# Re-plan of the step order and PSUM bank ring in a fused attention and FFN layer: projections, FFN filler between score steps, and weight-split timing

A Trainium2 kernel in raw Bass, reviewed for correctness before it was run.

## The reference

~~~python
import numpy as np
import jax
import jax.numpy as jnp
def _softmax(x, axis=-1):
    return jax.nn.softmax(x, axis=axis)
def _gelu(x):
    return jax.nn.gelu(x, approximate=True)
def _silu(x):
    return jax.nn.silu(x)
def _sigmoid(x):
    return jax.nn.sigmoid(x)
def _layernorm(x, axis=-1, eps=1e-05):
    m = jnp.mean(x, axis=axis, keepdims=True)
    v = jnp.var(x, axis=axis, keepdims=True)
    return (x - m) / jnp.sqrt(v + eps)
def _scatter_add(tgt, idx, src, axis=0):
    return tgt.at[idx].add(src)
def _segment_sum(src, seg, n):
    return jax.ops.segment_sum(src, seg, n)
kernel_name = 'mk_recurrent_d1_jaxref_r8_d03f1b'
def setup_inputs(seed: int=0):
    np.random.seed(seed)
    _w = jnp.asarray
    def _L0_attn_setup():
        import jax, jax.numpy as jnp
        import numpy as np
        B, SQ, H = (2, 256, 256)
        NH = 16
        HN = H // NH
        key = jax.random.key(seed)
        ks = jax.random.split(key, 6)
        query = jax.random.normal(ks[0], (B, SQ, H), dtype=jnp.float32)
        k_in = jax.random.normal(ks[1], (B, SQ, H), dtype=jnp.float32)
        v_in = jax.random.normal(ks[2], (B, SQ, H), dtype=jnp.float32)
        Wqkv = jax.random.normal(ks[3], (3 * H, H), dtype=jnp.float32) * (1.0 / np.sqrt(H))
        Wproj = jax.random.normal(ks[4], (H, H), dtype=jnp.float32) * (1.0 / np.sqrt(H))
        bproj = jnp.zeros((H,), dtype=jnp.float32)
        return {'query': query, 'key': k_in, 'value': v_in, 'Wqkv': Wqkv, 'Wproj': Wproj, 'bproj': bproj}
    _L0_attn_in = _L0_attn_setup()
    def _L0_ffn_setup():
        import jax, jax.numpy as jnp
        import numpy as np
        L, N, E, H, K = (256, 8, 256, 1024, 8)
        key = jax.random.key(seed)
        ks = jax.random.split(key, 6)
        return {'x': jax.random.normal(ks[0], (L, N, E), dtype=jnp.float32), 'proj1': jax.random.normal(ks[1], (H, E), dtype=jnp.float32) * 0.02, 'proj1_bias': jax.random.normal(ks[2], (H,), dtype=jnp.float32) * 0.02, 'proj2': jax.random.normal(ks[3], (E, H), dtype=jnp.float32) * 0.02, 'proj2_bias': jax.random.normal(ks[4], (E,), dtype=jnp.float32) * 0.02, 'gate_w': jax.random.normal(ks[5], (E, K), dtype=jnp.float32)}
    _L0_ffn_in = _L0_ffn_setup()
    _d = {'L0_attn_query': _L0_attn_in['query'], 'L0_attn_key': _L0_attn_in['key'], 'L0_attn_value': _L0_attn_in['value'], 'L0_attn_Wqkv': _L0_attn_in['Wqkv'], 'L0_attn_Wproj': _L0_attn_in['Wproj'], 'L0_attn_bproj': _L0_attn_in['bproj'], 'L0_ffn_proj1': _L0_ffn_in['proj1'], 'L0_ffn_proj1_bias': _L0_ffn_in['proj1_bias'], 'L0_ffn_proj2': _L0_ffn_in['proj2'], 'L0_ffn_proj2_bias': _L0_ffn_in['proj2_bias'], 'L0_ffn_gate_w': _L0_ffn_in['gate_w']}
    _x0 = _d['L0_attn_query']
    _d['L0_attn_query'] = jax.random.normal(jax.random.fold_in(jax.random.key(seed), 1), (4, 256, 256), dtype=_x0.dtype)
    del _x0
    return _d
def reference(L0_attn_query, L0_attn_key, L0_attn_value, L0_attn_Wqkv, L0_attn_Wproj, L0_attn_bproj, L0_ffn_proj1, L0_ffn_proj1_bias, L0_ffn_proj2, L0_ffn_proj2_bias, L0_ffn_gate_w):
    def _L0_attn_ref(query, key, value, Wqkv, Wproj, bproj):
        import jax, jax.numpy as jnp
        import numpy as np
        B, SQ, H = (2, 256, 256)
        NH = 16
        HN = H // NH
        b, sq, h = query.shape
        nh, hn = (NH, HN)
        norm = 1.0 / jnp.sqrt(jnp.asarray(hn, query.dtype))
        x = jnp.transpose(query, (1, 0, 2)).reshape(sq * b, h)
        mixed = x @ Wqkv.T
        mixed = mixed.reshape(sq, b, nh, 3, hn)
        q = mixed[..., 0, :]
        k = mixed[..., 1, :]
        v = mixed[..., 2, :]
        q = q.reshape(sq, b * nh, hn).transpose(1, 0, 2)
        k = k.reshape(sq, b * nh, hn).transpose(1, 0, 2)
        v = v.reshape(sq, b * nh, hn).transpose(1, 0, 2)
        attn = jnp.einsum('gqd,gkd->gqk', q, k) * norm
        attn = jax.nn.softmax(attn, axis=-1)
        ctx = jnp.einsum('gqk,gkd->gqd', attn, v)
        ctx = ctx.reshape(nh, b, sq, hn)
        ctx = jnp.transpose(ctx, (2, 1, 0, 3)).reshape(sq * b, h)
        out = ctx @ Wproj.T + bproj
        out = out.reshape(sq, b, h)
        return jnp.transpose(out, (1, 0, 2))
    def _L0_ffn_ref(x, proj1, proj1_bias, proj2, proj2_bias, gate_w):
        import jax, jax.numpy as jnp
        import numpy as np
        L, N, E, H, K = (256, 8, 256, 1024, 8)
        dst = jnp.argmax(jnp.einsum('lne,ek->lnk', x, gate_w), axis=-1)
        h = jax.nn.gelu(jnp.einsum('lne,he->lnh', x, proj1) + proj1_bias, approximate=False)
        out = jnp.einsum('lnh,eh->lne', h, proj2) + proj2_bias
        del dst
        return out
    x = L0_attn_query
    xn = _layernorm(x, axis=-1)
    s = _L0_attn_ref(xn, L0_attn_key, L0_attn_value, L0_attn_Wqkv, L0_attn_Wproj, L0_attn_bproj)
    g = _silu(_L0_ffn_ref(xn, L0_ffn_proj1, L0_ffn_proj1_bias, L0_ffn_proj2, L0_ffn_proj2_bias, L0_ffn_gate_w))
    x = x + s * g
    return x
_drawn_inputs = setup_inputs
def setup_inputs(seed=0):
    import zlib
    import numpy as np
    out = dict(_drawn_inputs(seed))
    spreads = {'L0_attn_bproj': (0.0, 2.0)}
    factors = {'L0_attn_Wqkv': 6.253,
     'L0_attn_Wproj': 6.218,
     'L0_ffn_proj1': 5.661,
     'L0_ffn_proj1_bias': 8.0,
     'L0_ffn_proj2': 4.859,
     'L0_ffn_proj2_bias': 8.0}
    for name, (base, spread) in spreads.items():
        noise = np.random.default_rng([zlib.crc32(name.encode()), seed]).standard_normal(out[name].shape)
        drawn = base * np.exp(spread * noise) if base else spread * noise
        out[name] = jnp.asarray(drawn.astype(out[name].dtype))
    for name, factor in factors.items():
        out[name] = (out[name] * factor).astype(out[name].dtype)
    return out
~~~

## The kernel before

This version passed the check below.

~~~python
import concourse.bass as bass
from concourse import mybir
from contextlib import ExitStack
B, SQ, E = 4, 256, 256
NH, HN = 16, 16
F = 1024
P = 128
TOK = B * SQ
TT = TOK // P
HALF = TOK // 2
KC = E // P
FC = F // P
EPS = 1e-5
SCALE = HN ** -0.5
HP = NH // 2
GROUPS = B * 4
STK = 48
STM = STK + 2
WARM = 6
VW = HN + 1
PAIRS = [(j, b) for half in range(2) for j in range(HP // 2) for b in (2 * half, 2 * half + 1)]
def build_order():
    order = [("XT", 0), ("KEEP",), ("QA", 0), ("QA", 1), ("XT", 1), ("QA", 2), ("QA", 3)]
    order += [("QK", 0, i) for i in range(4)]
    order += [("XT", 2), ("V", 0, 0), ("XT", 3), ("V", 0, 1)] + [("QK", 1, i) for i in range(4)]
    order += [("F1", n) for n in range(FC)]
    order += [("V", 1, p) for p in range(2)]
    gaps = [[("F2", n, 2 * part), ("F2", n, 2 * part + 1)] for n in range(TT // 2) for part in range(2)]
    gaps += [[("F1", n)] for n in range(FC, 2 * FC)]
    for n, gap in enumerate(gaps):
        order += gap
        order += [("S", 2 * n), ("S", 2 * n + 1)]
        if n and PAIRS[n - 1][1] == B - 1:
            order.append(("MT", PAIRS[n - 1][0]))
    assert len(gaps) == len(PAIRS)
    ffn = [("F2", n, part) for n in range(TT // 2, TT) for part in range(4)]
    for g in range(GROUPS):
        j, b = divmod(g, B)
        order += [("ST", 2 * g), ("ST", 2 * g + 1)]
        if g >= 1:
            order.append(("PV", g - 1))
        order.append(ffn.pop(0))
        if g == 1:
            order.append(("MT", HP // 2 - 1))
        if b == 3:
            order.append(("TURN", 0, j))
        if b == 1 and j >= 1:
            order.append(("TURN", 1, j - 1))
        if b >= 2 and j >= 1:
            u = 2 * (j - 1) + b - 2
            order += [("PJ", u, 0), ("PJ", u, 1)]
        if g == GROUPS - 1:
            order.append(("GATE",))
    return order + [("PJ", 6, 0), ("PJ", 7, 0), ("PV", GROUPS - 1), ("TURN", 1, 3), ("PJ", 6, 1), ("PJ", 7, 1)]
def layer_kernel(nc, x, wqkv, w1, b1, w2, b2, wp, bp, out):
    f32, f32r = mybir.dt.float32, mybir.dt.float32r
    ALU, ACT, AX = mybir.AluOpType, mybir.ActivationFunctionType, mybir.AxisListType
    order = build_order()
    def steps(*kinds):
        return [s for s in order if s[0] in kinds]
    ctx = ExitStack()
    with ctx:
        def sem(name):
            return ctx.enter_context(nc.semaphore(name))
        slab = 53184
        arena = ctx.enter_context(nc.sbuf_tensor("arena", [P, slab], f32))
        base = nc.sbuf_base - slab * 4
        used = [0]
        def at(name, shape, dtype, where=None):
            size = 4
            for n in shape[1:]:
                size *= n
            if where is None:
                where = used[0]
                used[0] += (size + 31) // 32 * 32
                assert used[0] <= slab * 4, (name, used[0])
            return nc.alloc_sbuf_tensor_at(name, shape, dtype, offset=base + where)
        KB = 1024
        hT_at = used[0]
        hTh = at("hTh", [P, FC, HALF], f32r)
        hTl_at = used[0]
        hTl = at("hTl", [P, FC, HALF], f32r)
        hG = at("hG", [P, FC, HALF], f32, hTl_at)
        xs = at("xs", [P, TT, E], f32, hT_at)
        stage_at = used[0]
        stage = at("stage", [P, 2, 4, 2, HALF], f32r)
        PT = at("PT", [P, 4, 2, 2, SQ], f32, stage_at)
        ctxn = at("ctxn", [P, KC, SQ], f32, stage_at + 16 * KB)
        ctxT = at("ctxT", [P, KC, SQ], f32, stage_at + 18 * KB)
        wph = at("wph", [P, KC, E], f32r, stage_at + 20 * KB)
        wpl = at("wpl", [P, KC, E], f32r, stage_at + 22 * KB)
        cTh = at("cTh", [P, 2, KC, SQ], f32r, stage_at + 24 * KB)
        cTl = at("cTl", [P, 2, KC, SQ], f32r, stage_at + 28 * KB)
        qs = at("qs", [P, HP, TOK], f32r)
        ks = at("ks", [P, HP, TOK], f32r)
        xTh_at = used[0]
        xTh = at("xTh", [P, KC, TOK], f32r)
        xTl_at = used[0]
        xTl = at("xTl", [P, KC, TOK], f32r)
        xb = at("xb", [P, TT, E], f32, xTh_at)
        fin = at("fin", [P, 4, E], f32, xTl_at)
        bg = at("bg", [P, 2, E], f32, xTl_at + 4 * KB)
        w1h = at("w1h", [P, KC, F], f32r)
        w1l_at = used[0]
        w1l = at("w1l", [P, KC, F], f32r)
        w1_raw = at("w1_raw", [P, KC, F], f32, w1l_at)
        w2h = at("w2h", [P, FC, E], f32r)
        w2l_at = used[0]
        w2l = at("w2l", [P, FC, E], f32r)
        w2_raw = at("w2_raw", [P, FC, E], f32, w2l_at)
        wps = at("wps", [P, KC, E], f32)
        wq_at = used[0]
        wqh = at("wqh", [P, 3, KC, E], f32r)
        wql_at = used[0]
        wql = at("wql", [P, 3, KC, E], f32r)
        wqkv_raw = at("wqkv_raw", [P, 3, KC, E], f32, wql_at)
        gate = at("gate", [P, TT, E], f32, wq_at)
        yh = at("yh", [P, 2, E], f32, wq_at + 8 * KB)
        th = at("th", [P, 2, E], f32, wq_at + 10 * KB)
        VA = at("VA", [P, TT, NH, VW], f32)
        ident = at("ident", [P, P], f32)
        ones = at("ones", [2, SQ], f32)
        warm = at("warm", [P, HALF // 2], f32, stage_at + 28 * KB)
        cd = at("cd", [P, 2, SQ], f32)
        b1s = at("b1s", [P, FC], f32)
        b2s = at("b2s", [P, E], f32)
        bps = at("bps", [P, E], f32)
        stats = at("stats", [P, TT, 6], f32)
        mv = at("mv", [P, TT, 2], f32)
        veps = at("veps", [P, TT], f32)
        mhalf = at("mhalf", [P, TT], f32)
        rstd = at("rstd", [P, TT], f32)
        shift = at("shift", [P, 4], f32)
        negm = at("negm", [P, HP // 2, 2, 2, 2, B], f32)
        mm = at("mm", [2 * HP * 2, 2, 2, P], f32r)
        rc = at("rc", [P, 2, SQ // 32], f32)
        bank = ctx.enter_context(nc.psum_tensor("bank", [P, 8, HALF], f32))
        x_in = [sem(f"x_in{b}") for b in range(B)]
        wqkv_in = [sem(f"wqkv_in{c}") for c in range(3)]
        w1_in, w2_in, wp_in, bias_in = (sem(n) for n in ("w1_in", "w2_in", "wp_in", "bias_in"))
        x_again = sem("x_again")
        stored = [sem(f"stored{u}") for u in range(TT)]
        ident_set, ident_ready, ones_ready, va_ones, mhalf_set = (
            sem(n) for n in ("ident_set", "ident_ready", "ones_ready", "va_ones", "mhalf_set"))
        wqkv_hi, wqkv_lo, w1_hi, w1_lo, w2_hi, w2_lo = (
            sem(n) for n in ("wqkv_hi", "wqkv_lo", "w1_hi", "w1_lo", "w2_hi", "w2_lo"))
        stats_done, mv_done, veps_done, rstd_done, xn_done = (
            sem(n) for n in ("stats_done", "mv_done", "veps_done", "rstd_done", "xn_done"))
        shift_done = sem("shift_done")
        xt_made, xt_hi, xt_lo = sem("xt_made"), sem("xt_hi"), sem("xt_lo")
        qk_made, qk_hi, qk_lo = sem("qk_made"), sem("qk_hi"), sem("qk_lo")
        v_made, v_out, f1_made, gelu_done = sem("v_made"), sem("v_out"), sem("f1_made"), sem("gelu_done")
        h_hi, h_lo, warm_set = sem("h_hi"), sem("h_lo"), sem("warm_set")
        stacked = [sem(f"stacked{h}") for h in range(2)]
        ones_rows = sem("ones_rows")
        s_made, max_done, st_made, exp_done = sem("s_made"), sem("max_done"), sem("st_made"), sem("exp_done")
        mt_made, m_hi, m_lo = sem("mt_made"), sem("m_hi"), sem("m_lo")
        m_rows = [sem(f"m_rows{j}") for j in range(HP // 2)]
        pv_made, cd_out, rc_done, norm_done = (sem(n) for n in ("pv_made", "cd_out", "rc_done", "norm_done"))
        turned, ct_hi, ct_lo, wp_hi, wp_lo = (sem(n) for n in ("turned", "ct_hi", "ct_lo", "wp_hi", "wp_lo"))
        f2_made, b2_half, yh_done, th_done, gate_done, bg_done, xb_done = (
            sem(n) for n in ("f2_made", "b2_half", "yh_done", "th_done", "gate_done", "bg_done", "xb_done"))
        pj_made, gated, fin_done = sem("pj_made"), sem("gated"), sem("fin_done")
        first_s = order.index(("S", 0))
        ring = ("QK", "V", "F1", "MT")
        def banks():
            home, free, taken, turn, count = {}, {}, {}, 0, {}
            for n, s in enumerate(order):
                kind = s[0]
                if kind in ("GATE", "TURN", "KEEP") or (kind == "F2" and s[2] > 0) or (kind == "PJ" and s[2] > 0):
                    continue
                if kind == "QA":
                    home[s] = (4 + s[1],)
                    continue
                count[kind] = count.get(kind, 0) + 1
                if kind == "XT":
                    home[s] = (2 * (s[1] % 2), 2 * (s[1] % 2) + 1)
                elif kind in ("S", "ST"):
                    slot = s[1] % (3 if kind == "S" else 2)
                    home[s] = (2 * slot, 2 * slot + 1)
                elif kind == "PV":
                    home[s] = (4 + s[1] % 2,)
                elif (kind in ring and s != ("MT", HP // 2 - 1)) or (kind == "F2" and s[1] < TT // 2):
                    home[s] = (4 + turn % 4,) if n < first_s else (6 + turn % 2,)
                    turn += 1
                elif kind == "F2" or s[:2] == ("PJ", TT - 1):
                    home[s] = (6,)
                else:
                    home[s] = (7,)
                free[s] = list(dict.fromkeys(taken[k] for k in home[s] if k in taken))
                done = {"XT": xt_lo, "QK": qk_lo, "V": v_out, "F1": gelu_done, "F2": yh_done, "MT": m_lo, "S": max_done,
                        "ST": exp_done, "PV": cd_out, "PJ": gated}[kind]
                for k in home[s]:
                    taken[k] = (done, count[kind] * (KC if kind == "XT" else 1))
            return home, free
        home, free = banks()
        def bank_of(*s):
            return bank[:, home[s][0], :]
        def scores_of(*s):
            return bank[:, home[s][0]:home[s][0] + 2, :].rearrange("p a (q c) -> p a q c", q=2)
        block = ctx.enter_context(nc.Block())
        @block.sync
        def _(sp):
            x_t = x.rearrange("(b p t) e -> p b (t e)", p=P, t=2)
            out_t = out.rearrange("(b p t) e -> p b t e", p=P, t=2)
            for b in range(2):
                sp.dma_start(xs[:, 2 * b:2 * b + 2, :], x_t[:, b, :]).then_inc(x_in[b], 16)
            for c in range(2):
                sp.dma_start(wqkv_raw[:, c], wqkv[c]).then_inc(wqkv_in[c], 16)
            for b in range(2, B):
                sp.dma_start(xs[:, 2 * b:2 * b + 2, :], x_t[:, b, :]).then_inc(x_in[b], 16)
            sp.dma_start(wqkv_raw[:, 2], wqkv[2]).then_inc(wqkv_in[2], 16)
            sp.dma_start(w1_raw[:], w1).then_inc(w1_in, 16)
            sp.dma_start(w2_raw[:], w2).then_inc(w2_in, 16)
            sp.dma_start(b1s[:], b1).then_inc(bias_in, 16)
            sp.dma_start(b2s[:], b2.to_broadcast([P, E])).then_inc(bias_in, 16)
            sp.dma_start(bps[:], bp.to_broadcast([P, E])).then_inc(bias_in, 16)
            for m in range(4):
                for odd in range(2):
                    row, src = 32 * m + HN * odd, 4 * HN * odd + HN * m
                    sp.dma_start(wps[row:row + HN], wp[src:src + HN]).then_inc(wp_in, 16)
            sp.wait_ge(ones_ready, 1)
            for par in range(2):
                sp.dma_start(ks[64 * par + STK:64 * par + STM, :, :].bitcast(f32)
                             .rearrange("p h (b t) -> p (h b) t", t=SQ),
                             ones[0:2, None, :].to_broadcast([2, HP * B, SQ])).then_inc(ones_rows, 16)
            for h in range(2):
                cols = slice(h * HALF, (h + 1) * HALF)
                for i in range(4):
                    stack, parts = (qs, (0, 0, 1)) if i < 2 else (ks, (0, 1, 0))
                    sp.wait_ge(qk_hi, 4 * h + i + 1)
                    sp.wait_ge(qk_lo, 4 * h + i + 1)
                    for n, part in enumerate(parts):
                        row = 64 * (i % 2) + n
                        sp.dma_start(stack[row:row + STK:3, :, cols].bitcast(f32),
                                     stage[:, h, i, part, :].bitcast(f32)).then_inc(stacked[h], 16)
            for j in range(HP // 2):
                if j == 2:
                    sp.wait_ge(f1_made, 2 * FC)
                    sp.dma_start(xb[:].rearrange("p (b t) e -> p b (t e)", t=2), x_t).then_inc(x_again, 16)
                sp.wait_ge(m_hi, j + 1)
                sp.wait_ge(m_lo, j + 1)
                for qt in range(2):
                    for part in range(2):
                        rows = qs[STK + part:P:64, 2 * j:2 * j + 2, :].rearrange("a h (b q t) -> a (h b) q t", q=2, t=P)
                        sp.dma_start(rows[:, :, qt, :].bitcast(f32),
                                     mm[qt * NH:(qt + 1) * NH, j % 2, part, :].bitcast(f32)).then_inc(m_rows[j], 16)
            for u in range(TT):
                sp.wait_ge(fin_done, u + 1)
                sp.dma_start(out_t[:, u // 2, u % 2, :],
                             fin[:, u % 4, :]).then_inc(stored[u], 16)
            for u in range(TT):
                sp.wait_ge(stored[u], 16)
        @block.gpsimd
        def _(pool):
            nc.gpsimd.memset(mhalf[:], -0.5).then_inc(mhalf_set, 1)
            nc.gpsimd.memset(ident[:], 0.0).then_inc(ident_set, 1)
            pool.wait_ge(ident_set, 1)
            nc.gpsimd.affine_select(out=ident[:], in_=ident[:], compare_op=ALU.not_equal, fill=1.0, base=0,
                                    pattern=[[-1, P]], channel_multiplier=1).then_inc(ident_ready, 1)
            nc.gpsimd.memset(ones[:], 1.0).then_inc(ones_ready, 1)
            nc.gpsimd.memset(VA[:, :, :, HN:VW], 1.0).then_inc(va_ones, 1)
            def rsqrt(b):
                pool.wait_ge(veps_done, b + 1)
                nc.gpsimd.tensor_tensor(rstd[:, 2 * b:2 * b + 2], veps[:, 2 * b:2 * b + 2],
                                        mhalf[:, 2 * b:2 * b + 2], ALU.pow).then_inc(rstd_done, 1)
            pool.wait_ge(mhalf_set, 1)
            def low_wqkv(c):
                pool.wait_ge(wqkv_hi, c + 1)
                nc.gpsimd.tensor_tensor(wql[:, c], wqkv_raw[:, c], wqh[:, c].bitcast(f32),
                                        ALU.subtract).then_inc(wqkv_lo, 1)
            rsqrt(0)
            low_wqkv(0)
            rsqrt(1)
            low_wqkv(1)
            rsqrt(2)
            rsqrt(3)
            low_wqkv(2)
            for kc in range(KC):
                pool.wait_ge(w1_hi, kc + 1)
                nc.gpsimd.tensor_tensor(w1l[:, kc, :], w1_raw[:, kc, :], w1h[:, kc, :].bitcast(f32),
                                        ALU.subtract).then_inc(w1_lo, 1)
            for q in range(2):
                pool.wait_ge(w2_hi, q + 1)
                fs = slice(4 * q, 4 * q + 4)
                nc.gpsimd.tensor_tensor(w2l[:, fs, :], w2_raw[:, fs, :], w2h[:, fs, :].bitcast(f32),
                                        ALU.subtract).then_inc(w2_lo, 1)
            for n in range(2 * FC):
                pool.wait_ge(h_hi, n + 1)
                nc.gpsimd.tensor_tensor(hTl[:, n % FC, :], hG[:, n % FC, :], hTh[:, n % FC, :].bitcast(f32),
                                        ALU.subtract).then_inc(h_lo, 1)
            pool.wait_ge(wp_hi, 1)
            nc.gpsimd.tensor_tensor(wpl[:], wps[:], wph[:].bitcast(f32), ALU.subtract).then_inc(wp_lo, 1)
            pool.wait_ge(x_again, 16)
            pool.wait_ge(bias_in, 48)
            for u in range(TT):
                pool.wait_ge(gate_done, u + 1)
                if u >= 2:
                    pool.wait_ge(xb_done, u - 1)
                nc.gpsimd.tensor_tensor(bg[:, u % 2, :], gate[:, u, :], bps[:], ALU.mult).then_inc(bg_done, 1)
                pool.wait_ge(bg_done, u + 1)
                nc.gpsimd.tensor_tensor(xb[:, u, :], xb[:, u, :], bg[:, u % 2, :], ALU.add).then_inc(xb_done, 1)
        @block.scalar
        def _(act):
            act.wait_ge(warm_set, 1)
            nc.scalar.activation(rc[0:1, 0, 0:1], warm[0:1, 0:1], ACT.Gelu)
            def split_wqkv(c):
                act.wait_ge(wqkv_in[c], 16)
                nc.scalar.activation(wqh[:, c], wqkv_raw[:, c], ACT.Copy).then_inc(wqkv_hi, 1)
            def norm_apply(b):
                act.wait_ge(shift_done, b + 1)
                for t in (2 * b, 2 * b + 1):
                    nc.scalar.activation(xs[:, t, :], xs[:, t, :], ACT.Identity, scale=rstd[:, t:t + 1],
                                         bias=shift[:, t:t + 1]).then_inc(xn_done, 1)
            split_wqkv(0)
            norm_apply(0)
            split_wqkv(1)
            n_qk = n_v = n_f1 = n_mt = 0
            for s in order:
                if s[0] == "XT":
                    b = s[1]
                    act.wait_ge(xt_made, b + 1)
                    for kc in range(KC):
                        nc.scalar.activation(xTh[:, kc, b * SQ:(b + 1) * SQ], bank[:, home[("XT", b)][kc], 0:SQ],
                                             ACT.Copy).then_inc(xt_hi, 1)
                    if b == 0:
                        norm_apply(1)
                        split_wqkv(2)
                elif s[0] == "QK":
                    h, i = s[1:]
                    act.wait_ge(qk_made, n_qk + 1)
                    nc.scalar.activation(stage[:, h, i, 0, :], bank_of(*s), ACT.Copy,
                                         scale=SCALE if i < 2 else 1.0).then_inc(qk_hi, 1)
                    n_qk += 1
                    if n_qk in (2, 4):
                        act.wait_ge(w1_in, 16)
                        kc = n_qk // 2 - 1
                        nc.scalar.activation(w1h[:, kc, :], w1_raw[:, kc, :], ACT.Copy).then_inc(w1_hi, 1)
                    if n_qk == 8:
                        act.wait_ge(w2_in, 16)
                        for q in range(2):
                            fs = slice(4 * q, 4 * q + 4)
                            nc.scalar.activation(w2h[:, fs, :], w2_raw[:, fs, :], ACT.Copy).then_inc(w2_hi, 1)
                elif s[0] == "V":
                    h, p = s[1:]
                    act.wait_ge(v_made, n_v + 1)
                    tt = 4 * h + 2 * p
                    nc.scalar.activation(VA[:, tt:tt + 2, :, 0:HN],
                                         bank_of(*s).rearrange("p (t n d) -> p t n d", t=2, d=HN),
                                         ACT.Copy).then_inc(v_out, 1)
                    n_v += 1
                elif s[0] == "F1":
                    f = s[1] % FC
                    if n_f1 == 0:
                        act.wait_ge(bias_in, 48)
                        act.wait_ge(xt_made, B)
                    if n_f1 == FC:
                        act.wait_ge(f2_made, TT // 2)
                    act.wait_ge(f1_made, n_f1 + 1)
                    nc.scalar.activation(hG[:, f, :], bank_of(*s), ACT.Gelu,
                                         bias=b1s[:, f:f + 1]).then_inc(gelu_done, 1)
                    n_f1 += 1
                    act.wait_ge(gelu_done, n_f1)
                    nc.scalar.activation(hTh[:, f, :], hG[:, f, :], ACT.Copy).then_inc(h_hi, 1)
                elif s[0] == "MT":
                    if s[1] >= 2:
                        act.wait_ge(m_rows[s[1] - 2], 64)
                    act.wait_ge(mt_made, n_mt + 1)
                    nc.scalar.activation(mm[:, s[1] % 2, 0, :], bank_of(*s)[0:2 * HP * 2, 0:P], ACT.Copy).then_inc(m_hi, 1)
                    n_mt += 1
                elif s[0] == "ST":
                    w = s[1]
                    act.wait_ge(st_made, w + 1)
                    if w < 4:
                        act.wait_ge(stacked[0], 192)
                    if w >= 4:
                        act.wait_ge(pv_made, (w - 4) // 2 + 1)
                    nc.scalar.activation(PT[:, w % 4], scores_of(*s), ACT.Exp).then_inc(exp_done, 1)
                    if w == 4:
                        act.wait_ge(wp_in, 128)
                        act.wait_ge(stacked[1], 192)
                        nc.scalar.activation(wph[:], wps[:], ACT.Copy).then_inc(wp_hi, 1)
                elif s[0] == "F2" and s[2] == 3:
                    u = s[1]
                    act.wait_ge(yh_done, u + 1)
                    if u >= 2:
                        act.wait_ge(gate_done, u - 1)
                    nc.scalar.activation(th[:, u % 2, :], yh[:, u % 2, :], ACT.Tanh).then_inc(th_done, 1)
                elif s[0] == "TURN":
                    kc, j = s[1:]
                    act.wait_ge(turned, KC * j + kc + 1)
                    if j >= 2:
                        act.wait_ge(pj_made, 2 * (j - 1))
                    nc.scalar.activation(cTh[:, j % 2, kc, :], ctxT[:, kc, :], ACT.Copy).then_inc(ct_hi, 1)
        @block.vector
        def _(dve):
            def norm_stats(b):
                dve.wait_ge(x_in[b], 16)
                for t in (2 * b, 2 * b + 1):
                    nc.vector.bn_stats(stats[:, t, :], xs[:, t, :]).then_inc(stats_done, 1)
            def norm_shift(b):
                dve.wait_ge(rstd_done, b + 1)
                nc.vector.scalar_tensor_tensor(shift[:, 2 * b:2 * b + 2], mv[:, 2 * b:2 * b + 2, 0], -1.0,
                                               rstd[:, 2 * b:2 * b + 2], ALU.mult, ALU.mult).then_inc(shift_done, 1)
            def norm_eps(b):
                for t in (2 * b, 2 * b + 1):
                    dve.wait_ge(stats_done, t + 1)
                    nc.vector.bn_aggr(mv[:, t, :], stats[:, t, :]).then_inc(mv_done, 1)
                dve.wait_ge(mv_done, 2 * b + 2)
                nc.vector.tensor_scalar_add(veps[:, 2 * b:2 * b + 2], mv[:, 2 * b:2 * b + 2, 1],
                                            EPS).then_inc(veps_done, 1)
            def norm_apply(b):
                dve.wait_ge(rstd_done, b + 1)
                for t in (2 * b, 2 * b + 1):
                    nc.vector.tensor_scalar(xs[:, t, :], xs[:, t, :], mv[:, t, 0:1], rstd[:, t:t + 1],
                                            ALU.subtract, ALU.mult).then_inc(xn_done, 1)
            def finish_gate(u):
                dve.wait_ge(yh_done, u + 1)
                dve.wait_ge(th_done, u + 1)
                nc.vector.scalar_tensor_tensor(gate[:, u, :], th[:, u % 2, :], 1.0, yh[:, u % 2, :],
                                               ALU.add, ALU.mult).then_inc(gate_done, 1)
            nc.vector.memset(warm[:], 0.0).then_inc(warm_set, 1)
            norm_stats(0)
            norm_eps(0)
            norm_stats(1)
            norm_shift(0)
            norm_eps(1)
            norm_stats(2)
            norm_shift(1)
            n_qk = n_mt = 0
            for s in order:
                if s[0] == "XT":
                    b = s[1]
                    cols = slice(b * SQ, (b + 1) * SQ)
                    for kc in range(KC):
                        dve.wait_ge(xt_hi, KC * b + kc + 1)
                        nc.vector.tensor_tensor(xTl[:, kc, cols], bank[:, home[("XT", b)][kc], 0:SQ],
                                                xTh[:, kc, cols].bitcast(f32), ALU.subtract).then_inc(xt_lo, 1)
                    if b == 0:
                        norm_eps(2)
                        norm_stats(3)
                    if b == 1:
                        norm_eps(3)
                        norm_apply(2)
                elif s[0] == "QK":
                    h, i = s[1:]
                    dve.wait_ge(qk_hi, n_qk + 1)
                    nc.vector.scalar_tensor_tensor(stage[:, h, i, 1, :], bank_of(*s),
                                                   SCALE if i < 2 else 1.0, stage[:, h, i, 0, :].bitcast(f32),
                                                   ALU.mult, ALU.subtract).then_inc(qk_lo, 1)
                    n_qk += 1
                    if n_qk == 1:
                        norm_apply(3)
                elif s[0] == "S":
                    j, b = PAIRS[s[1] // 2]
                    dve.wait_ge(s_made, s[1] + 1)
                    nc.vector.tensor_reduce(negm[:, j, :, :, s[1] % 2, b].rearrange("p q a -> p a q"), scores_of(*s),
                                            axis=AX.X, op=ALU.max, negate=True).then_inc(max_done, 1)
                elif s[0] == "MT":
                    dve.wait_ge(m_hi, n_mt + 1)
                    nc.vector.tensor_tensor(mm[:, s[1] % 2, 1, :], bank_of(*s)[0:2 * HP * 2, 0:P],
                                            mm[:, s[1] % 2, 0, :].bitcast(f32), ALU.subtract).then_inc(m_lo, 1)
                    n_mt += 1
                elif s[0] == "PV":
                    g = s[1]
                    j, b = divmod(g, B)
                    kc, odd = divmod(b, 2)
                    dve.wait_ge(pv_made, g + 1)
                    if g == 0:
                        dve.wait_ge(stacked[1], 192)
                    if g >= 2:
                        dve.wait_ge(norm_done, g - 1)
                    nc.vector.transpose(cd[:, g % 2, :], bank_of(*s)[:, 0:SQ]).then_inc(cd_out, 1)
                    tv = cd[:, g % 2, :].rearrange("p (c r) -> p c r", r=32)
                    dve.wait_ge(cd_out, g + 1)
                    nc.vector.reciprocal(rc[:, g % 2], tv[:, :, HN]).then_inc(rc_done, 1)
                    dve.wait_ge(rc_done, g + 1)
                    if j >= 1:
                        dve.wait_ge(turned, KC * (j - 1) + kc + 1)
                    nc.vector.tensor_tensor(
                        ctxn[:, kc, :].rearrange("p (c r) -> p c r", r=32)[:, :, HN * odd:HN * (odd + 1)],
                        tv[:, :, 0:HN], rc[:, g % 2, :, None].to_broadcast([P, SQ // 32, HN]),
                        ALU.mult).then_inc(norm_done, 1)
                    if odd:
                        dve.wait_ge(norm_done, g + 1)
                        if j >= 1:
                            dve.wait_ge(ct_lo, KC * (j - 1) + kc + 1)
                        nc.vector.transpose(ctxT[:, kc, :], ctxn[:, kc, :]).then_inc(turned, 1)
                elif s[0] == "F2" and s[2] == 3:
                    u = s[1]
                    if u == 0:
                        dve.wait_ge(bias_in, 48)
                        nc.vector.tensor_scalar(b2s[:], b2s[:], 0.5, None, ALU.mult).then_inc(b2_half, 1)
                        dve.wait_ge(b2_half, 1)
                        dve.wait_ge(v_made, 4)
                    dve.wait_ge(f2_made, u + 1)
                    if u >= 2:
                        dve.wait_ge(gate_done, u - 1)
                    nc.vector.scalar_tensor_tensor(yh[:, u % 2, :], bank_of("F2", u, 0)[:, 0:E], 0.5, b2s[:],
                                                   ALU.mult, ALU.add).then_inc(yh_done, 1)
                    if u >= 1:
                        finish_gate(u - 1)
                elif s[0] == "GATE":
                    finish_gate(TT - 1)
                elif s[0] == "TURN":
                    kc, j = s[1:]
                    dve.wait_ge(ct_hi, KC * j + kc + 1)
                    nc.vector.tensor_tensor(cTl[:, j % 2, kc, :], ctxT[:, kc, :],
                                            cTh[:, j % 2, kc, :].bitcast(f32), ALU.subtract).then_inc(ct_lo, 1)
                elif s[0] == "PJ" and s[2] == KC - 1:
                    u = s[1]
                    dve.wait_ge(pj_made, u + 1)
                    dve.wait_ge(xb_done, u + 1)
                    if u >= 4:
                        dve.wait_ge(stored[u - 4], 16)
                    dst = fin[:, u % 4, :]
                    nc.vector.tensor_tensor(dst, bank_of("PJ", u, 0)[:, 0:E], gate[:, u, :], ALU.mult).then_inc(gated, 1)
                    dve.wait_ge(gated, u + 1)
                    nc.vector.tensor_tensor(dst, dst, xb[:, u, :], ALU.add).then_inc(fin_done, 1)
        @block.tensor
        def _(pe):
            def product(dst, lhs, rhs, chunks, first=True, last=True, rhs_hi=None, lhs_lo=None, rhs_lo=None,
                        passes=((0, 0), (1, 0), (0, 1))):
                todo = [(kc, a, b) for a, b in passes for kc in chunks]
                for n, (kc, a, b) in enumerate(todo):
                    if rhs_hi and (a, b) == (0, 0):
                        pe.wait_ge(rhs_hi[0], rhs_hi[1] + n + 1)
                    if rhs_lo and (a, b) == (0, 1):
                        pe.wait_ge(rhs_lo[0], rhs_lo[1] + n - 2 * len(chunks) + 1)
                    if lhs_lo and (a, b, kc) == (1, 0, chunks[0]):
                        pe.wait_ge(*lhs_lo)
                    m = nc.tensor.matmul(dst, lhs(kc, a), rhs(kc, b), start=first and n == 0,
                                         stop=last and n == len(todo) - 1)
                return m
            def wait_free(s):
                for done, value in free[s]:
                    pe.wait_ge(done, value)
            def warm_up():
                for _ in range(WARM):
                    nc.tensor.matmul(bank[:, 7, 0:HALF // 2], warm[:, 0:P], warm[:], start=True, stop=True)
            def project(s, at, width):
                i = s[2]
                cols = slice(at, at + width)
                seen = KC * (cols.stop // SQ - 1)
                return product(bank_of(*s)[:, at % HALF:at % HALF + width],
                               lambda kc, a: (wqh, wql)[a][:, i // 2, kc, (i % 2) * P:(i % 2 + 1) * P],
                               lambda kc, a: (xTh, xTl)[a][:, kc, cols], range(KC),
                               rhs_hi=(xt_hi, seen), lhs_lo=(wqkv_lo, i // 2 + 1), rhs_lo=(xt_lo, seen))
            pe.wait_ge(warm_set, 1)
            warm_up()
            pe.wait_ge(ident_ready, 1)
            for s in order:
                if s[0] == "XT":
                    b = s[1]
                    wait_free(s)
                    for t in range(2):
                        pe.wait_ge(xn_done, 2 * b + t + 1)
                        for kc in range(KC):
                            last = nc.tensor.transpose(bank[:, home[("XT", b)][kc], 0:SQ][:, t * P:(t + 1) * P],
                                                       xs[:, 2 * b + t, kc * P:(kc + 1) * P], ident[:])
                    last.then_inc(xt_made, 1)
                elif s[0] == "KEEP":
                    nc.tensor.matmul(bank[:, 7, 0:P], warm[:, 0:P], warm[:, 0:P], start=True, stop=True)
                elif s[0] == "QA":
                    pe.wait_ge(wqkv_hi, s[1] // 2 + 1)
                    project(("QK", 0, s[1]), 0, SQ)
                elif s[0] == "QK":
                    h, i = s[1:]
                    pe.wait_ge(wqkv_hi, i // 2 + 1)
                    wait_free(s)
                    last = project(s, h * HALF + (SQ if h == 0 else 0), SQ if h == 0 else HALF)
                    last.then_inc(qk_made, 1)
                elif s[0] == "V":
                    h, p = s[1:]
                    pe.wait_ge(wqkv_lo, 3)
                    wait_free(s)
                    for t in range(2):
                        c = (4 * h + 2 * p + t) * P
                        last = product(bank_of(*s)[:, t * E:(t + 1) * E],
                                       lambda kc, a: (xTh, xTl)[a][:, kc, c:c + P],
                                       lambda kc, a: (wqh, wql)[a][:, 2, kc, :], range(KC))
                    last.then_inc(v_made, 1)
                elif s[0] == "F1":
                    h, f = divmod(s[1], FC)
                    pe.wait_ge(w1_hi, 2)
                    wait_free(s)
                    product(bank_of(*s),
                            lambda kc, a: (w1h, w1l)[a][:, kc, f * P:(f + 1) * P],
                            lambda kc, a: (xTh, xTl)[a][:, kc, h * HALF:(h + 1) * HALF], range(KC),
                            lhs_lo=(w1_lo, 2)).then_inc(f1_made, 1)
                elif s[0] == "S":
                    j, b = PAIRS[s[1] // 2]
                    hp = 2 * j + s[1] % 2
                    if s[1] in (0, B * HP // 2):
                        pe.wait_ge(stacked[b // 2], 192)
                    wait_free(s)
                    for qt in range(2):
                        for par in range(2):
                            rows = slice(64 * par, 64 * par + STK)
                            c = b * SQ + qt * P
                            last = nc.tensor.matmul(scores_of(*s)[:, par, qt, :], qs[rows, hp, c:c + P],
                                                    ks[rows, hp, b * SQ:(b + 1) * SQ], start=True, stop=True)
                    last.then_inc(s_made, 1)
                elif s[0] == "MT":
                    j = s[1]
                    pe.wait_ge(max_done, 2 * (PAIRS.index((j, B - 1)) + 1))
                    wait_free(s)
                    nc.tensor.transpose(bank_of(*s)[0:2 * HP * 2, 0:P], negm[:, j].rearrange("p q a h b -> p (q a h b)"),
                                        ident[:]).then_inc(mt_made, 1)
                elif s[0] == "ST":
                    j, b = divmod(s[1] // 2, B)
                    hp = 2 * j + s[1] % 2
                    if b == 0 and s[1] % 2 == 0:
                        pe.wait_ge(m_rows[j], 64)
                        pe.wait_ge(ones_rows, 32)
                    wait_free(s)
                    for kt in range(2):
                        for par in range(2):
                            rows = slice(64 * par, 64 * par + STM)
                            c = b * SQ + kt * P
                            last = nc.tensor.matmul(scores_of(*s)[:, par, kt, :], ks[rows, hp, c:c + P],
                                                    qs[rows, hp, b * SQ:(b + 1) * SQ], start=True, stop=True)
                    last.then_inc(st_made, 1)
                elif s[0] == "F2":
                    u, part = s[1:]
                    fs = range(2 * part, 2 * part + 2)
                    c = (u % 4) * P
                    pe.wait_ge(h_lo, FC * (u // 4) + fs[-1] + 1)
                    if part == 0:
                        pe.wait_ge(w2_lo, 2)
                        wait_free(s)
                    m = product(bank_of("F2", u, 0)[:, 0:E],
                                lambda fc, a: (hTh, hTl)[a][:, fc, c:c + P],
                                lambda fc, a: (w2h, w2l)[a][:, fc, :], fs, first=part == 0, last=part == 3)
                    if part == 3:
                        m.then_inc(f2_made, 1)
                elif s[0] == "PV":
                    g = s[1]
                    j, b = divmod(g, B)
                    pe.wait_ge(exp_done, 2 * g + 2)
                    if g == 0:
                        pe.wait_ge(v_out, 4)
                        pe.wait_ge(va_ones, 1)
                        pe.wait_ge(gelu_done, 2 * FC)
                    wait_free(s)
                    for kt in range(2):
                        for m in range(4):
                            w = 2 * g + m // 2
                            last = nc.tensor.matmul(bank_of(*s)[32 * m:32 * m + VW, 0:SQ], VA[:, 2 * b + kt, 4 * j + m, :],
                                                    PT[:, w % 4, m % 2, kt, :], start=(kt == 0), stop=(kt == 1))
                    last.then_inc(pv_made, 1)
                elif s[0] == "PJ":
                    u, kc = s[1:]
                    j, qt = divmod(u, 2)
                    pe.wait_ge(ct_hi, KC * j + kc + 1)
                    if u == 0:
                        pe.wait_ge(wp_lo, 1)
                    if kc == 0:
                        wait_free(s)
                    last = product(bank_of("PJ", u, 0)[:, 0:E],
                                   lambda k, a: (cTh, cTl)[a][:, j % 2, k, qt * P:(qt + 1) * P],
                                   lambda k, a: (wph, wpl)[a][:, k, :], range(kc, kc + 1),
                                   first=kc == 0, last=kc == KC - 1, lhs_lo=(ct_lo, KC * j + kc + 1),
                                   passes=((0, 0), (0, 1), (1, 0)))
                    if kc == KC - 1:
                        last.then_inc(pj_made, 1)
def kernel(**inputs):
    import numpy as np
    import concourse.bacc as bacc
    from concourse.bass_utils import run_bass_kernel_spmd
    a = {n: np.asarray(v) for n, v in inputs.items()}
    x = a["L0_attn_query"].reshape(TOK, E)
    w = a["L0_attn_Wqkv"].reshape(2, 2, 4, 3, HN, E)
    qk = w[:, :, :, 0:2].transpose(3, 1, 4, 2, 0, 5).reshape(2 * E, E)
    v = w[:, :, :, 2].transpose(2, 0, 1, 3, 4).reshape(E, E)
    def chunks(wt):
        return np.ascontiguousarray(wt.reshape(-1, P, wt.shape[1]).transpose(1, 0, 2))
    arrays = {
        "x": x,
        "wqkv": np.stack([chunks(c.T) for c in (qk[:E], qk[E:], v)]),
        "w1": chunks(a["L0_ffn_proj1"].T),
        "b1": np.ascontiguousarray(a["L0_ffn_proj1_bias"].reshape(FC, P).T),
        "w2": chunks(a["L0_ffn_proj2"].T),
        "b2": a["L0_ffn_proj2_bias"].reshape(1, E),
        "wp": chunks(a["L0_attn_Wproj"].T),
        "bp": a["L0_attn_bproj"].reshape(1, E),
    }
    nc = bacc.Bacc("TRN2", target_bir_lowering=False, num_devices=1)
    f32 = mybir.dt.float32
    args = [nc.dram_tensor(n, v.shape, f32, kind="ExternalInput").ap() for n, v in arrays.items()]
    out = nc.dram_tensor("out", (TOK, E), f32, kind="ExternalOutput").ap()
    layer_kernel(nc, *args, out)
    r = run_bass_kernel_spmd(nc, [arrays], core_ids=[0])
    return r.results[0]["out"].reshape(B, SQ, E)
~~~

## The change

The change simplifies the opening of the tensor-engine schedule and spreads the FFN work more evenly between the score steps. A weighted filler places F2 and F1 steps by accumulated cost, and six second-half F2 steps (`AHEAD`) move ahead of the softmax phase to lighten it. Ring steps before the first score step rotate over banks 5 to 7. The row-max transposes come later, and the split of the output-projection weight moves from the exp phase to just before the second half of F1.

~~~diff
--- before.py
+++ after.py
@@ -15,34 +15,42 @@
 HP = NH // 2
 GROUPS = B * 4
 STK = 48
 STM = STK + 2
-WARM = 6
+WARM = 5
+AHEAD = 6
 VW = HN + 1
 PAIRS = [(j, b) for half in range(2) for j in range(HP // 2) for b in (2 * half, 2 * half + 1)]
 def build_order():
-    order = [("XT", 0), ("KEEP",), ("QA", 0), ("QA", 1), ("XT", 1), ("QA", 2), ("QA", 3)]
-    order += [("QK", 0, i) for i in range(4)]
-    order += [("XT", 2), ("V", 0, 0), ("XT", 3), ("V", 0, 1)] + [("QK", 1, i) for i in range(4)]
+    order = [("XT", 0), ("XT", 1)] + [("QK", 0, i) for i in range(4)]
+    order += [("XT", 2), ("XT", 3)] + [("QK", 1, i) for i in range(4)]
+    order += [("V", 0, p) for p in range(2)]
     order += [("F1", n) for n in range(FC)]
     order += [("V", 1, p) for p in range(2)]
-    gaps = [[("F2", n, 2 * part), ("F2", n, 2 * part + 1)] for n in range(TT // 2) for part in range(2)]
-    gaps += [[("F1", n)] for n in range(FC, 2 * FC)]
-    for n, gap in enumerate(gaps):
-        order += gap
+    ffn = [("F2", u, part) for u in range(TT) for part in range(4)]
+    filler = [(s, 1) for s in ffn[:4 * TT // 2]] + [(("F1", n), 1.9) for n in range(FC, 2 * FC)]
+    filler += [(s, 1) for s in ffn[4 * TT // 2:4 * TT // 2 + AHEAD]]
+    ffn = ffn[4 * TT // 2 + AHEAD:]
+    share = sum(w for _, w in filler) / len(PAIRS)
+    at = 0
+    for n in range(len(PAIRS)):
+        while filler and at < (n + 1) * share - 0.5:
+            step, w = filler.pop(0)
+            order.append(step)
+            at += w
         order += [("S", 2 * n), ("S", 2 * n + 1)]
-        if n and PAIRS[n - 1][1] == B - 1:
-            order.append(("MT", PAIRS[n - 1][0]))
-    assert len(gaps) == len(PAIRS)
-    ffn = [("F2", n, part) for n in range(TT // 2, TT) for part in range(4)]
+        if n >= 2 and PAIRS[n - 2][1] == B - 1 and PAIRS[n - 2][0] < 2:
+            order.append(("MT", PAIRS[n - 2][0]))
+    assert not filler
     for g in range(GROUPS):
         j, b = divmod(g, B)
         order += [("ST", 2 * g), ("ST", 2 * g + 1)]
         if g >= 1:
             order.append(("PV", g - 1))
-        order.append(ffn.pop(0))
-        if g == 1:
-            order.append(("MT", HP // 2 - 1))
+        if j == 0 or b <= 1:
+            order.append(ffn.pop(0))
+        if g in (1, 2):
+            order.append(("MT", g + 1))
         if b == 3:
             order.append(("TURN", 0, j))
         if b == 1 and j >= 1:
             order.append(("TURN", 1, j - 1))
@@ -50,8 +58,9 @@
             u = 2 * (j - 1) + b - 2
             order += [("PJ", u, 0), ("PJ", u, 1)]
         if g == GROUPS - 1:
             order.append(("GATE",))
+    assert not ffn
     return order + [("PJ", 6, 0), ("PJ", 7, 0), ("PV", GROUPS - 1), ("TURN", 1, 3), ("PJ", 6, 1), ("PJ", 7, 1)]
 def layer_kernel(nc, x, wqkv, w1, b1, w2, b2, wp, bp, out):
     f32, f32r = mybir.dt.float32, mybir.dt.float32r
     ALU, ACT, AX = mybir.AluOpType, mybir.ActivationFunctionType, mybir.AxisListType
@@ -160,9 +169,9 @@
         turned, ct_hi, ct_lo, wp_hi, wp_lo = (sem(n) for n in ("turned", "ct_hi", "ct_lo", "wp_hi", "wp_lo"))
         f2_made, b2_half, yh_done, th_done, gate_done, bg_done, xb_done = (
             sem(n) for n in ("f2_made", "b2_half", "yh_done", "th_done", "gate_done", "bg_done", "xb_done"))
         pj_made, gated, fin_done = sem("pj_made"), sem("gated"), sem("fin_done")
-        first_s = order.index(("S", 0))
+        first_s, late = order.index(("S", 0)), order.index(("F2", TT // 2, 0))
         ring = ("QK", "V", "F1", "MT")
         def banks():
             home, free, taken, turn, count = {}, {}, {}, 0, {}
             for n, s in enumerate(order):
@@ -179,10 +188,10 @@
                     slot = s[1] % (3 if kind == "S" else 2)
                     home[s] = (2 * slot, 2 * slot + 1)
                 elif kind == "PV":
                     home[s] = (4 + s[1] % 2,)
-                elif (kind in ring and s != ("MT", HP // 2 - 1)) or (kind == "F2" and s[1] < TT // 2):
-                    home[s] = (4 + turn % 4,) if n < first_s else (6 + turn % 2,)
+                elif (kind in ring and not (kind == "MT" and n > late)) or (kind == "F2" and s[1] < TT // 2):
+                    home[s] = (5 + turn % 3,) if n < first_s else (6 + turn % 2,)
                     turn += 1
                 elif kind == "F2" or s[:2] == ("PJ", TT - 1):
                     home[s] = (6,)
                 else:
@@ -354,8 +363,11 @@
                     if n_f1 == 0:
                         act.wait_ge(bias_in, 48)
                         act.wait_ge(xt_made, B)
                     if n_f1 == FC:
+                        act.wait_ge(wp_in, 128)
+                        act.wait_ge(stacked[1], 192)
+                        nc.scalar.activation(wph[:], wps[:], ACT.Copy).then_inc(wp_hi, 1)
                         act.wait_ge(f2_made, TT // 2)
                     act.wait_ge(f1_made, n_f1 + 1)
                     nc.scalar.activation(hG[:, f, :], bank_of(*s), ACT.Gelu,
                                          bias=b1s[:, f:f + 1]).then_inc(gelu_done, 1)
@@ -375,12 +387,8 @@
                         act.wait_ge(stacked[0], 192)
                     if w >= 4:
                         act.wait_ge(pv_made, (w - 4) // 2 + 1)
                     nc.scalar.activation(PT[:, w % 4], scores_of(*s), ACT.Exp).then_inc(exp_done, 1)
-                    if w == 4:
-                        act.wait_ge(wp_in, 128)
-                        act.wait_ge(stacked[1], 192)
-                        nc.scalar.activation(wph[:], wps[:], ACT.Copy).then_inc(wp_hi, 1)
                 elif s[0] == "F2" and s[2] == 3:
                     u = s[1]
                     act.wait_ge(yh_done, u + 1)
                     if u >= 2:
~~~

## The check

The check is the build for the chip, then a run in the instruction-level simulator with its race detector on. The run must end, and the outputs must be finite and agree with the reference within bounds. The ways it can end:

A. it passes
B. a data race: two accesses to the same memory (SBUF, PSUM or DRAM) that nothing orders, a PSUM bank conflict among them
C. a semaphore race: a wait that different increments can meet, or an increment or clear that is not ordered with a wait and can change what the wait sees
D. deadlock or hang: instructions wait on each other for ever, whether the build finds the cycle, the simulator stops, or the run times out
E. NaN or inf turns up in an output or on the way
F. wrong values: finite, but they differ from the reference by more than the check allows
G. a read of memory that was never written or still holds another tile's data, or an access out of bounds
H. the build refuses the kernel: no space, an operand or instruction that the hardware rules do not allow, or a check of the builder such as low-precision accumulation
I. the chip stops the program with an error

## The review, before the run

**Schedule counts.** The filler weighs 16 + 8·1.9 + 6 = 37.2, so the share is 2.325 per pair. The last threshold is 36.7 and the last item is taken at 36.2, so `assert not filler` holds. Ten F2 steps remain. They go to g = 0..3 and g = 4, 5, 8, 9, 12, 13, so `assert not ffn` holds.

**Least trusted place: the first-half Q/K projections.** The old order had four `("QA", i)` steps. Each ran `project(("QK", 0, s[1]), 0, SQ)` and filled columns 0..255 of the bank that QK(0, i) uses. The new order has no QA step, and the tensor branch for QK is not in the diff. It still reads `project(s, h * HALF + (SQ if h == 0 else 0), SQ if h == 0 else HALF)`. For h = 0 that is `at = 256`, `width = 256`, so only `bank_of(*s)[:, 256:512]` is written. Nothing computes Q or K for batch 0.

The readers still take the whole bank:
- ACT runs `nc.scalar.activation(stage[:, h, i, 0, :], bank_of(*s), ACT.Copy, ...)` over 512 columns.
- DVE then reads the same 512 columns for the low part.

The ring now starts at bank 5, so QK(0,0), (0,1), (0,2), (0,3) sit in banks 5, 6, 7, 5.
- `warm_up()` zeroes only `bank[:, 7, 0:HALF // 2]`, which covers QK(0,2).
- Columns 0..255 of banks 5 and 6 have no earlier writer. XT uses banks 0 to 3.
- `start=True` does not initialise unwritten columns. The Trainium skill's PSUM page says it clears status bits, not data.

The first QK copy therefore reads never-written PSUM, which the simulator holds as NaN. NaN lands in `stage[:, 0, 0, 0, 0:256]`. The stacking DMAs carry it into the batch 0 columns of `qs` and `ks`, and then the scores, maxima, exp and output of batch 0 follow. The semaphores do not notice, because `qk_made` still rises once per QK step.

**Checked and found safe:**
- QK order: `seen` is 2 for h = 0 and 6 for h = 1, and the in-order `xt_hi`/`xt_lo` waits cover the columns that are read.
- S2 takes banks 4 and 5. Bank 5 was last used by V(1,0), and `free` gives `v_out` 3.
- F2(0) and F2(1) both land in bank 7. F2(1,0) waits for `yh_done` 1, which DVE can reach after S0 and S1.
- Late steps: F2(4) onward use bank 6, and MT1, MT2 and MT3 (n > `late`) use bank 7. F2(4,0) waits for `gelu_done` 16, and PJ(0) waits for `m_lo` 4. No other group opens in bank 6 while an F2 sum is split around S steps.
- MT waits: `max_done` 20, 24, 28, 32, each after the score steps it needs. `mm` reuse waits on `m_rows[s[1] - 2]`.
- Moved `wph` split: it overlays `stage[:, 1, 1, 0]`, and `act.wait_ge(stacked[1], 192)` protects it. `wp_in` reaches 128 with no dependence on ACT. Pool takes `wp_hi` after its 16 `h_lo` steps, and PJ waits for `wp_lo`.
- hG/hTl reuse at F1 8 still waits for `f2_made` 4, and all of F2 0..3 comes earlier in PE order.
- `gate`, `yh` and `th` over the wqkv space still wait for `v_made` 4.
- `finish_gate(5)` runs at g = 5 and `finish_gate(7)` at GATE, before the PJ steps that need them. No cycle was found.
- `warm` overlays `stage[:, 1, 3, 0]`, written only after `qk_made` 8.

The remaining doubt is how the tool names the fault: as NaN, or as an unwritten read. With NaN-filled memory, a NaN in the copy's result or the output is the likelier report.

A 2%, B 3%, C 1%, D 2%, E 52%, F 6%, G 32%, H 1%, I 1%.

Forecast: E

## The result

The version read memory that it had not written, or went out of bounds.

~~~text
RuntimeError: Attempt to read data for psum tensor bank (id: 1) accessed memory that's partially uninitialized
~~~

## The repair

A later version passed the same check. Against the failing version:

~~~diff
--- before.py
+++ after.py
@@ -16,14 +16,14 @@
 GROUPS = B * 4
 STK = 48
 STM = STK + 2
-WARM = 5
+WARM = 6
 AHEAD = 6
 VW = HN + 1
 PAIRS = [(j, b) for half in range(2) for j in range(HP // 2) for b in (2 * half, 2 * half + 1)]
 def build_order():
-    order = [("XT", 0), ("XT", 1)] + [("QK", 0, i) for i in range(4)]
-    order += [("XT", 2), ("XT", 3)] + [("QK", 1, i) for i in range(4)]
-    order += [("V", 0, p) for p in range(2)]
+    order = [("XT", 0), ("KEEP",), ("QA", 0), ("QA", 1), ("XT", 1), ("QA", 2), ("QA", 3)]
+    order += [("QK", 0, i) for i in range(4)]
+    order += [("XT", 2), ("V", 0, 0), ("XT", 3), ("V", 0, 1)] + [("QK", 1, i) for i in range(4)]
     order += [("F1", n) for n in range(FC)]
     order += [("V", 1, p) for p in range(2)]
     ffn = [("F2", u, part) for u in range(TT) for part in range(4)]
@@ -190,7 +190,7 @@
                 elif kind == "PV":
                     home[s] = (4 + s[1] % 2,)
                 elif (kind in ring and not (kind == "MT" and n > late)) or (kind == "F2" and s[1] < TT // 2):
-                    home[s] = (5 + turn % 3,) if n < first_s else (6 + turn % 2,)
+                    home[s] = (4 + turn % 4,) if n < first_s else (6 + turn % 2,)
                     turn += 1
                 elif kind == "F2" or s[:2] == ("PJ", TT - 1):
                     home[s] = (6,)
~~~

## Which parts matter

Each of these was run through the same check:

- only the part of the repair at lines 19 to 19 (from `WARM = 5`) of the failing version: read memory that it had not written, or went out of bounds, as before
- only the part of the repair at lines 24 to 26 (from `order = [("XT", 0), ("XT", 1)] + [("QK", 0, i) for i in range(4)]`) of the failing version: gave wrong values ("output 0 (4, 256, 256): relative error 5.059e-01 (under 2e-2 is asked for); farthest at (1, 54, 105): -337.0909729003906 for -1341.87060546875")
- only the part of the repair at lines 193 to 193 (from `home[s] = (5 + turn % 3,) if n < first_s else (6 + turn % 2,)`) of the failing version: read memory that it had not written, or went out of bounds, as before
- the repair without its part at lines 19 to 19 (from `WARM = 5`) of the failing version: passed the check
- the repair without its part at lines 24 to 26 (from `order = [("XT", 0), ("XT", 1)] + [("QK", 0, i) for i in range(4)]`) of the failing version: read memory that it had not written, or went out of bounds, as before
- the repair without its part at lines 193 to 193 (from `home[s] = (5 + turn % 3,) if n < first_s else (6 + turn % 2,)`) of the failing version: gave wrong values ("output 0 (4, 256, 256): relative error 5.059e-01 (under 2e-2 is asked for); farthest at (1, 54, 105): -337.0909729003906 for -1341.87060546875")

## Why

**The fault.** The new `build_order` drops the four `("QA", i)` steps, but the tensor branch for QK was left as it was. For the first half it still runs `project(s, h * HALF + (SQ if h == 0 else 0), SQ if h == 0 else HALF)`. With h = 0 this gives `at = 256` and `width = 256`, so only columns 256 to 511 of the bank are written. Columns 0 to 255, which hold Q and K of batch 0, were the work of `project(("QK", 0, s[1]), 0, SQ)` in the QA branch, and no step reaches that branch any more.

**How the message comes about.** The ring gives QK(0,0) to QK(0,3) the banks 5, 6, 7 and 5.
- The XT steps before them use banks 0 to 3.
- `warm_up()` writes `bank[:, 7, 0:HALF // 2]` only.
- So when `qk_made` reaches 1, bank 5 has its upper 256 columns written and its lower 256 never written.
- ACT then runs `nc.scalar.activation(stage[:, h, i, 0, :], bank_of(*s), ACT.Copy,` over all 512 columns. DVE reads the same columns only after `qk_hi`.

The read is half initialised, which fits "partially uninitialized". The semaphore counts are right, since `qk_made` still rises once per QK step; the missing data leaves no trace in them.

**What the runs decide.**
- Restoring the step order alone (lines 24 to 26) removes the read error. The repair without those lines keeps it. The missing QA steps are therefore the reported fault.
- The ring line (193) does nothing for the read error on its own, but it is needed once QA is back: without it the values are wrong.
- `WARM` has no part in the fault. The repair without it passed, and restoring it alone changed nothing.

**Why the ring line is needed.** QA writes into the bank of its QK step, not into its own entry `home[s] = (4 + s[1],)`. With `5 + turn % 3`, QA 0 and QA 3 both write columns 0 to 255 of bank 5, and QA does not call `wait_free`. PE runs QA 3 before QK(0,0), so ACT finds the i = 3 K columns where the i = 0 Q columns should be. With `4 + turn % 4` the four open half-results have four separate banks. That three-bank ring would break the old opening, but in the failing version, which has no QA, it is not what stops the run.

The repair is a cure, not a silencing: batch 0 is computed again, and the outputs agree.

**Not settled.** The message names no instruction; the ACT copy is derived from engine order. It also does not say what "id: 1" counts; `bank` is the name of the whole PSUM tensor. The repair also restores KEEP and the old places of V(0,0) and V(0,1), and no run separates these from QA. The overwrite of QA 0 by QA 3 is read from the code; the tool shows only the error of 5.059e-01 and the element farthest off. A repair that keeps the new order and the three-bank ring would widen QK to `project(s, h * HALF, HALF)` for both halves (not run).

## On a chip

It would do harm on a chip: the Trainium skill's PSUM page says that bytes a matmul does not write keep their old data, that the first kernel of a fresh process reads zeros, and that nothing resets PSUM between kernels within a process, so ACT would copy zeros or leftovers as Q and K of batch 0. The output would be wrong with no error raised. This rests on that page and on the code; no chip run is shown.

## The review in hindsight

The review found the cause. The step that decided it was working out `at = 256`, `width = 256` for h = 0 and setting that against the 512-column reads by ACT and DVE.

It chose another letter, E at 52% against G at 32%. The step that went wrong was "With NaN-filled memory, a NaN in the copy's result or the output is the likelier report." That assumed the copy would complete. The first event in its own trace is a read of unwritten PSUM, and the check stopped at a read of partly unwritten PSUM and reported no NaN.

One smaller flaw: it has the "output of batch 0" follow. The four PV steps of one `j`, one for each `b`, fill `ctxn` together, and the PJ steps of that `j` give output batch `j`, so batch 0's heads feed every output batch. The wrong-values runs have their farthest error in batch 1.

## What to carry to other kernels

When a step is removed from a schedule list, look up what its branch wrote and confirm that another step now writes those columns. Compare the width of each producer with the width its consumers read, because a semaphore that counts steps stays correct when half the data is gone. When a ring of banks shrinks, count how many partial results are open at once, including steps that write into another step's bank without waiting for it to be free. If the first bad event is a read of PSUM that no step has written, this simulator can stop at that read, before any NaN is reported; a chip gives no such report.
